# A change to a kernel

A Trainium2 kernel in Tile for eight cores. Each change is traced through the code before it is run; then its result is given, and at the end why.

## The inputs

From the reference program:

~~~python
kernel_name = 'mk_macaron_d1_jaxref_r8_64c3c9'
_drawn_inputs = setup_float32
def setup_float32(seed: int=0):
    np.random.seed(seed)
    _w = jnp.asarray
    def _L0_attn_setup():
        import jax, jax.numpy as jnp
        import numpy as np
        import math
        DIM = 128
        HEADS = 16
        DIM_K = DIM // HEADS
        SEQ = 256
        def _rope_tables(seq_len, dim):
            pos = jnp.arange(seq_len, dtype=jnp.float32)[:, None]
            freqs = jnp.exp(jnp.arange(0, dim, 2, dtype=jnp.float32) * (-math.log(10000.0) / dim))
            ang = pos * freqs
            return (jnp.cos(ang), jnp.sin(ang))
        def _apply_rope(x, cos, sin):
            even = x[..., ::2]
            odd = x[..., 1::2]
            return jnp.concatenate([even * cos - odd * sin, even * sin + odd * cos], axis=-1)
        key = jax.random.key(0)
        ks = jax.random.split(key, 6)
        B, S, D = (2, SEQ, DIM)
        scale = 1.0 / math.sqrt(D)
        return {'x': jax.random.normal(ks[0], (B, S, D), dtype=jnp.float32), 'wq': jax.random.normal(ks[1], (D, D), dtype=jnp.float32) * scale, 'wk': jax.random.normal(ks[2], (D, D), dtype=jnp.float32) * scale, 'wv': jax.random.normal(ks[3], (D, D), dtype=jnp.float32) * scale, 'wo_w': jax.random.normal(ks[4], (D, D), dtype=jnp.float32) * scale, 'wo_b': jax.random.normal(ks[5], (D,), dtype=jnp.float32) * 0.01}
    _L0_attn_in = _L0_attn_setup()
    def _L0_ffn_setup():
        import jax, jax.numpy as jnp
        import numpy as np
        E = 16
        K = 4
        B, S, H, I = (4, 128, 128, 256)
        key = jax.random.key(0)
        k0, k1, k2, k3 = jax.random.split(key, 4)
        scale = 0.02
        return {'hidden_states': jax.random.normal(k0, (B, S, H), jnp.float32), 'router_w': jax.random.normal(k1, (H, E), jnp.float32) * scale, 'router_b': jnp.zeros((E,), jnp.float32), 'w1': jax.random.normal(k2, (E, H, I), jnp.float32) * scale, 'b1': jnp.zeros((E, I), jnp.float32), 'w2': jax.random.normal(k3, (E, I, H), jnp.float32) * scale, 'b2': jnp.zeros((E, H), jnp.float32)}
    _L0_ffn_in = _L0_ffn_setup()
    _d = {'L0_attn_x': _L0_attn_in['x'], 'L0_attn_wq': _L0_attn_in['wq'], 'L0_attn_wk': _L0_attn_in['wk'], 'L0_attn_wv': _L0_attn_in['wv'], 'L0_attn_wo_w': _L0_attn_in['wo_w'], 'L0_attn_wo_b': _L0_attn_in['wo_b'], 'L0_ffn_router_w': _L0_ffn_in['router_w'], 'L0_ffn_router_b': _L0_ffn_in['router_b'], 'L0_ffn_w1': _L0_ffn_in['w1'], 'L0_ffn_b1': _L0_ffn_in['b1'], 'L0_ffn_w2': _L0_ffn_in['w2'], 'L0_ffn_b2': _L0_ffn_in['b2']}
    _x0 = _d['L0_attn_x']
    _d['L0_attn_x'] = jax.random.normal(jax.random.fold_in(jax.random.key(0), 1), (1, 2048, 128), dtype=_x0.dtype)
    del _x0
    return _d
def setup_float32(seed=0):
    import zlib
    import numpy as np
    out = dict(_drawn_inputs(seed))
    spreads = {'L0_ffn_router_b': (0.0, 0.1), 'L0_ffn_b1': (0.0, 0.8), 'L0_ffn_b2': (0.0, 0.1)}
    factors = {'L0_attn_wo_b': 4.698, 'L0_ffn_w1': 2.998, 'L0_ffn_w2': 2.694}
    for name, (base, spread) in spreads.items():
        noise = np.random.default_rng([zlib.crc32(name.encode()), seed]).standard_normal(out[name].shape)
        drawn = base * np.exp(spread * noise) if base else spread * noise
        out[name] = jnp.asarray(drawn.astype(out[name].dtype))
    for name, factor in factors.items():
        out[name] = (out[name] * factor).astype(out[name].dtype)
    return out
def setup_inputs():
    return {k: jnp.asarray(v).astype(jnp.bfloat16) for k, v in setup_float32(0).items()}
~~~

## The kernel

This version passes the check below. Parts that the changes do not touch are left out, as marked.

~~~python
import math
import numpy as np
import concourse.bass as bass
from concourse import mybir
BF = mybir.dt.bfloat16
F32 = mybir.dt.float32
U32 = mybir.dt.uint32
ALU = mybir.AluOpType
ACTF = mybir.ActivationFunctionType
AX = mybir.AxisListType
E, I, H = 16, 256, 128
NH, DK = 16, 8
KC = 128 + NH * 9
LIMIT = 70.0
GROUPS = [list(range(8))]
def input_shard_spec():
    return {"L0_attn_x": (None, ("core_a", "core_b", "hbm"), None)}
def _rope_table():
    pos = np.arange(2048, dtype=np.float32)[:, None]
    freqs = np.exp(np.arange(0, 128, 2, dtype=np.float32) * (-math.log(10000.0) / 128)).astype(np.float32)
    ang = (pos * freqs).astype(np.float32)
    cos, sin = np.cos(ang), np.sin(ang)
# ... lines 23 to 30 left out
def _consts():
    ident = np.eye(128, dtype=np.float32)
    mask = np.zeros((128, 4), np.float32)
    mask[np.arange(128), (np.arange(128) // 8) % 4] = 1.0
    iota = np.tile(np.arange(16, dtype=np.uint32), (128, 4)).view(np.float32)
    return np.concatenate([ident, mask, iota], axis=1)
def kernel(tc, ins, outs):
    nc = tc.nc
    ET = mybir.EngineType
# ... lines 40 to 43 left out
    with ExitStack() as ctx:
        P = ctx.enter_context(tc.sbuf_pool(name="persist", bufs=1))
        W = ctx.enter_context(tc.sbuf_pool(name="work", bufs=2))
        HB = ctx.enter_context(tc.sbuf_pool(name="hid", bufs=8))
        JB = ctx.enter_context(tc.sbuf_pool(name="hidj", bufs=4))
        SM = ctx.enter_context(tc.sbuf_pool(name="small", bufs=4))
        PB = ctx.enter_context(tc.sbuf_pool(name="probs", bufs=4))
        PSP = ctx.enter_context(tc.psum_pool(name="ps", bufs=1))
        count = [0]
        def bank(b, shape, nm, dt=F32):
            count[0] += 1
            return PSP.tile(shape, dt, name=f"{nm}_{count[0]}", offset=2048 * b)
        x_bf = P.tile([128, 2, H], BF, name="x_bf")
        cst = P.tile([128, 196], F32, name="cst")
        ident = cst[:, 0:128]
        maskj = cst[:, 128:132]
        iota4 = cst[:, 132:196].bitcast(U32).rearrange("p (j e) -> p j e", j=4)
        b1p = P.tile([128, I], BF, name="b1p")
        b1T = P.tile([128, 2, E], F32, name="b1T")
        ind = [P.tile([128, 4, 128], BF, name=f"ind{u}") for u in range(4)]
        warm = P.tile([128, 512], BF, name="warm")
        econ = P.tile([128, 3], F32, name="econ")
        nhalf = P.tile([128, 1], F32, name="nhalf")
        w1 = [P.tile([128, 4, I], BF, name=f"w1_{j}") for j in range(4)]
        w2 = [P.tile([128, 4, I], BF, name=f"w2_{j}") for j in range(4)]
        rw = P.tile([128, E], BF, name="rw")
        rwf = P.tile([128, E], F32, name="rwf")
        identb = P.tile([128, 128], BF, name="identb")
        maskT = P.tile([128, 4, 128], BF, name="maskT")
        rb = P.tile([128, E], BF, name="rb")
        b2r = P.tile([16, H], BF, name="b2r")
        wraw = P.tile([128, 4, 128], BF, name="wraw")
        wob = P.tile([128, H], BF, name="wob")
        rope = P.tile([128, 2, 256], F32, name="rope")
# ... lines 78 to 81 left out
        def load_w1(j, eng):
            eng.dma_start(out=w1[j][:], in_=ins["L0_ffn_w1"][4 * j:4 * j + 4, :, :].rearrange("e h i -> h e i"))
        def load_w2(j, eng):
            eng.dma_start(out=w2[j][:], in_=ins["L0_ffn_w2"][4 * j:4 * j + 4, :, :].rearrange("e (p c) h -> p e (c h)", c=2))
        def row(ap, n):
            return ap.rearrange("(o e) -> o e", o=1).broadcast_to([128, n])
# ... lines 88 to 107 left out
        nc.sync.dma_start(out=wob[:], in_=row(ins["L0_attn_wo_b"][:], H))
        def ind_copy(u):
            nc.scalar.copy(out=ind[u][:], in_=ident[:, 4 * u:4 * u + 4].unsqueeze(2).broadcast_to([128, 4, 128]))
        pool_pid = nc.gpsimd.partition_id()
        pool_slot = [(pool_pid + (i + 1)) % 8 for i in range(7)]
        def warm_up(n, b):
            wps = bank(b, [128, 512], "wps")
            for _ in range(n):
                nc.tensor.matmul(wps[:], lhsT=warm[:, 0:128], rhs=warm[:], start=True, stop=True)
        warm_up(6, 7)
        def ln_stats(src):
            st = SM.tile([128, 6], F32, tag="st", name="st")
            nc.vector.bn_stats(out=st[:], in_=src)
            mv = SM.tile([128, 2], F32, tag="mv", name="mv")
            nc.vector.bn_aggr(out=mv[:], in_=st[:])
            rs = SM.tile([128, 1], F32, tag="rs", name="rs")
            ve = SM.tile([128, 1], F32, tag="ve", name="ve")
            nc.vector.tensor_scalar_add(ve[:], mv[:, 1:2], 1e-5)
            nc.gpsimd.tensor_tensor(out=rs[:], in0=ve[:], in1=nhalf[:], op=ALU.pow)
            return mv, rs
        def ln_apply(src, dst, mv, rs):
            nc.vector.tensor_scalar(out=dst, in0=src, scalar1=mv[:, 0:1], scalar2=rs[:], op0=ALU.subtract, op1=ALU.mult)
        class Moe:
            def __init__(self, t, xs, nm, xT, ps, hps, pos, engs, share=(), merge=(4, 1)):
                self.share, self.merge = share, merge
                self.t, self.xs, self.nm = t, xs, f"{nm}{t}"
                self.ps, self.hps, self.pos = ps, hps, pos
                self.xTf_copy, self.c_copy = engs
                self.hT, self.hp, self.po, self.added, self.pooled = {}, {}, {}, 0, False
                self.xT = xT[:, t * 128:(t + 1) * 128]
                self.acc = [P.tile([128, H], F32, name=f"acc{self.nm}_{k}") for k in range(3)]
            def pre(self):
                mv, rs = ln_stats(self.xs)
                yield
                xn = W.tile([128, H], F32, tag="xn", name="xn")
                ln_apply(self.xs, xn[:], mv, rs)
                ch = bank(self.ps, [128, 512], "ch")
                pt, pl, pc, pb = ch[:, 0:128], ch[:, 128:144], ch[0:16, 144:272], ch[:, 272:400]
                nc.tensor.transpose(out=pt, in_=xn[:], identity=ident)
                nc.vector.tensor_copy(out=self.xT, in_=pt)
                xTf = W.tile([128, H], F32, tag="xTf", name="xTf")
                self.xTf_copy(out=xTf[:], in_=pt)
                yield
                nc.tensor.matmul(pl, lhsT=xTf[:], rhs=rwf[:], start=True, stop=True)
                lg = SM.tile([128, E], F32, tag="lg", name="lg")
                nc.vector.tensor_tensor(out=lg[:], in0=pl, in1=rb[:], op=ALU.add)
                for _ in self.weights(lg[:]):
                    pass
                yield
                nc.tensor.transpose(out=pc, in_=self.cw[:], identity=ident)
                cT = SM.tile([16, 128], BF, tag="cT", name="cT")
                self.c_copy(out=cT[:], in_=pc)
                yield
                nc.tensor.matmul(pb, lhsT=cT[:], rhs=b2r[:], start=True, stop=True)
                pbS = W.tile([128, H], F32, tag="pbS", name="pbS")
                self.c_copy(out=pbS[:], in_=pb)
                self.pool_add(pbS)
                yield
            def weights(self, lg):
                v8 = SM.tile([128, 8], F32, tag="v8", name="v8")
                nc.vector.max(out=v8[:], in_=lg)
                z = SM.tile([128, 3], F32, tag="z", name="z")
                nc.vector.tensor_tensor(out=z[:], in0=v8[:, 1:4], in1=v8[:, 0:1].broadcast_to([128, 3]), op=ALU.subtract)
                ez = P.tile([128, 4], F32, name=f"ez{self.nm}")
                nc.gpsimd.memset(ez[:, 0:1], 1.0)
                nc.gpsimd.tensor_tensor(out=ez[:, 1:4], in0=econ[:], in1=z[:], op=ALU.pow)
                i8 = SM.tile([128, 8], U32, tag="i8", name="i8")
                nc.vector.max_index(out=i8[:], in_max=v8[:], in_values=lg)
                eq = SM.tile([128, 4, E], F32, tag="eq", name="eq")
                nc.vector.tensor_tensor(out=eq[:], in0=iota4, in1=i8[:, 0:4].unsqueeze(2).broadcast_to([128, 4, E]), op=ALU.is_equal)
                yield
                ssum = SM.tile([128, 1], F32, tag="ssum", name="ssum")
                nc.vector.tensor_reduce(out=ssum[:], in_=ez[:], axis=AX.X, op=ALU.add)
                eqw = SM.tile([128, 4, E], F32, tag="eqw", name="eqw")
                nc.vector.tensor_tensor(out=eqw[:], in0=eq[:], in1=ez[:].unsqueeze(2).broadcast_to([128, 4, E]), op=ALU.mult)
                ri = SM.tile([128, 1], F32, tag="ri", name="ri")
                nc.vector.reciprocal(out=ri[:], in_=ssum[:])
                em = SM.tile([128, E], F32, tag="em", name="em")
                nc.vector.tensor_reduce(out=em[:], in_=eqw[:].rearrange("p j e -> p e j"), axis=AX.X, op=ALU.add)
                self.cw = P.tile([128, E], F32, name=f"cw{self.nm}")
                nc.vector.tensor_scalar(out=self.cw[:], in0=em[:], scalar1=ri[:], scalar2=0.5, op0=ALU.mult, op1=ALU.mult)
            def bias(self, u):
                hp = bank(self.hps[u], [128, 2, 4, 128], "hp")
                for c in range(2):
                    nc.tensor.matmul(hp[:, c, :, :], lhsT=b1p[:].rearrange("e (p c) -> e c p", c=2)[:, c, :],
                                     rhs=ind[u][:], start=True, stop=True, skip_group_check=True)
                self.hp[u] = hp
            def l1(self, u):
                if u not in self.hp:
                    self.bias(u)
                hp = self.hp.pop(u)
                for c in range(2):
                    for ee in range(4):
                        wt = w1[u][:, ee, :].rearrange("h (p c) -> h c p", c=2)
                        nc.tensor.matmul(hp[:, c, ee, :], lhsT=wt[:, c, :], rhs=self.xT, start=False, stop=True,
                                         skip_group_check=True)
                hT = HB.tile([128, 2, 4, 128], BF, tag="hT", name="hT")
                nc.scalar.activation(out=hT[:].rearrange("p c e n -> p (c e n)"), in_=hp[:].rearrange("p c e n -> p (c e n)"), func=ACTF.Gelu)
                self.hT[u] = [[hT[:, c, ee, :] for c in range(2)] for ee in range(4)]
            def l2(self, u):
                hT = self.hT.pop(u)
                po = bank(self.pos[u], [128, 4, H], "po")
                for ee in range(4):
                    for c in range(2):
                        nc.tensor.matmul(po[:, ee, :], lhsT=hT[ee][c], rhs=w2[u][:, ee, c * 128:(c + 1) * 128],
                                         start=(c == 0), stop=(c == 1))
                self.po[u] = {ee: po[:, ee, :] for ee in range(4)}
            def pool_add(self, what):
                acc = self.acc[2][:]
                nc.gpsimd.tensor_tensor(out=acc, in0=acc if self.pooled else self.xs, in1=what[:], op=ALU.add)
                self.pooled = True
            def by_pool(self, po, cw):
                tmp = W.tile([128, H], F32, tag="tmp", name="tmp")
                nc.scalar.activation(out=tmp[:], in_=po, func=ACTF.Copy, scale=cw)
                self.pool_add(tmp)
            def add(self, u):
                po = self.po.pop(u)
                self.added += 1
                for ee in po:
                    e = 4 * u + ee
                    cw = self.cw[:, e:e + 1]
                    if (u, ee) in self.share:
                        self.by_pool(po[ee], cw)
                        continue
                    acc = self.acc[ee % 2]
                    if self.added == 1 and ee < 2:
                        nc.vector.tensor_scalar(out=acc[:], in0=po[ee], scalar1=cw, scalar2=None, op0=ALU.mult)
                    else:
                        nc.vector.scalar_tensor_tensor(out=acc[:], in0=po[ee], scalar=cw, in1=acc[:],
                                                       op0=ALU.mult, op1=ALU.add)
                    if (self.added, ee) == self.merge:
                        nc.vector.tensor_tensor(out=acc[:], in0=acc[:], in1=self.acc[2][:], op=ALU.add)
            def add_last(self, u, y, other, send):
                po, (a, b, c) = self.po.pop(u), self.acc
                for ee, acc in ((0, a), (1, b), (2, a), (None, b), (3, a)):
                    if ee == 2:
                        other.final_sum(y[0][:])
                        send(0)
                    if ee is None:
                        nc.vector.tensor_tensor(out=b[:], in0=b[:], in1=c[:], op=ALU.add)
                    else:
                        nc.vector.scalar_tensor_tensor(out=acc[:], in0=po[ee], scalar=self.cw[:, 4 * u + ee:4 * u + ee + 1], in1=acc[:],
                                                       op0=ALU.mult, op1=ALU.add)
                self.final(y[1][:])
            def final(self, dst):
                nc.vector.tensor_tensor(out=dst, in0=self.acc[0][:], in1=self.acc[1][:], op=ALU.add)
        w1c = P.tile([128, E, I], BF, name="w1c")
        rwc = P.tile([128, E], BF, name="rwc")
        rw2 = P.tile([128, E], F32, name="rw2")
        xn2 = [P.tile([128, H], F32, name=f"xn2_{t}") for t in range(2)]
        c_dram = nc.dram_tensor("c_scratch", [E, 128], BF, kind="Internal")
        def fold_biases():
            nc.vector.tensor_tensor(out=rw2[:], in0=rwf[:], in1=rwc[:], op=ALU.subtract)
            nc.vector.tensor_copy(out=rw2[0:1, :], in_=rb[0:1, :])
            yield
            for j in range(4):
                for k in range(2):
                    w = w1[j][:, 2 * k:2 * k + 2, :]
                    nc.vector.tensor_tensor(out=w, in0=w, in1=w1c[:, 4 * j + 2 * k:4 * j + 2 * k + 2, :], op=ALU.subtract)
                nc.sync.dma_start(out=w1[j][0:1, :, :], in_=ins["L0_ffn_b1"][4 * j:4 * j + 4, :].rearrange("(o e) i -> o e i", o=1))
                yield
        class Moe2(Moe):
            def pre(self):
                mv, rs = ln_stats(self.xs)
                yield
                xn = xn2[self.t]
                ln_apply(self.xs[:, 1:H], xn[:, 1:H], mv, rs)
                ch = bank(self.ps, [128, 400], "ch")
                pt, pl, pc, pb = ch[:, 0:128], ch[:, 128:144], ch[0:16, 144:272], ch[:, 272:400]
                nc.tensor.transpose(out=pt, in_=xn[:], identity=ident)
                nc.vector.tensor_copy(out=self.xT, in_=pt)
                xTf = W.tile([128, H], F32, tag="xTf", name="xTf")
                self.xTf_copy(out=xTf[:], in_=pt)
                yield
                nc.tensor.matmul(pl, lhsT=xTf[:], rhs=rw2[:], start=True, stop=True)
                yield from self.weights(pl)
                yield
                nc.tensor.transpose(out=pc, in_=self.cw[:], identity=ident)
                self.cT = P.tile([16, 128], BF, name=f"cT2_{self.t}")
                self.c_copy(out=self.cT[:], in_=pc)
                if self.t == 1:
                    yield
                    nc.tensor.matmul(pb, lhsT=self.cT[:], rhs=b2r[:], start=True, stop=True)
                    pbS = W.tile([128, H], F32, tag="pbS", name="pbS")
                    act(out=pbS[:], in_=pb)
                    self.pool_add(pbS)
                else:
                    nc.sync.dma_start(out=c_dram[:, :], in_=self.cT[:])
                    self.cB = P.tile([128, E, 128], BF, name="cB")
                    nc.sync.dma_start(out=self.cB[:], in_=c_dram[:, :].rearrange("(o e) n -> o e n", o=1).broadcast_to([128, E, 128]))
                    yield
            def l1(self, u):
                hp = bank(self.hps[u], [128, 2, 4, 128], "hp")
                for c in range(2):
                    for ee in range(4):
                        wt = w1[u][:, ee, :].rearrange("h (p c) -> h c p", c=2)
                        nc.tensor.matmul(hp[:, c, ee, :], lhsT=wt[:, c, :], rhs=self.xT, start=True, stop=True)
                hT = HB.tile([128, 2, 4, 128], BF, tag="hT", name="hT")
                nc.scalar.activation(out=hT[:].rearrange("p c e n -> p (c e n)"), in_=hp[:].rearrange("p c e n -> p (c e n)"), func=ACTF.Gelu)
                self.hT[u] = hT
            def scale(self, u, eng, parts=range(2)):
                for i in parts:
                    h = self.hT[u][:, i, :, :]
                    eng.tensor_tensor(out=h, in0=h, in1=self.cB[:, 4 * u:4 * u + 4, :], op=ALU.mult)
            def l2_sum(self, u, first=False, last=False, chunks=(0, 1)):
                if first:
                    self.sum = bank(self.pos[0], [128, H], "posum")
                    nc.tensor.matmul(self.sum[:], lhsT=self.cT[:], rhs=b2r[:], start=True, stop=False)
                hT = self.hT[u]
                for c in chunks:
                    for ee in range(4):
                        nc.tensor.matmul(self.sum[:], lhsT=hT[:, c, ee, :], rhs=w2[u][:, ee, c * 128:(c + 1) * 128],
                                         start=False, stop=(last and c == 1 and ee == 3))
            def final_sum(self, dst):
                nc.vector.tensor_tensor(out=dst, in0=self.sum[:], in1=self.xs, op=ALU.add)
            def l2(self, u, shared=False):
                ees = [ee for ee in range(4) if ((u, ee) in self.share) == shared]
                po = bank((self.shared_bank if shared else self.pos)[u], [128, len(ees), H], "po")
                for i, ee in enumerate(ees):
                    for c in range(2):
                        nc.tensor.matmul(po[:, i, :], lhsT=self.hT[u][:, c, ee, :], rhs=w2[u][:, ee, c * 128:(c + 1) * 128],
                                         start=(c == 0), stop=(c == 1))
                    self.po.setdefault(u, {})[ee] = po[:, i, :]
            def add_shared(self, u):
                for ee in range(4):
                    if (u, ee) in self.share:
                        self.by_pool(self.po[u].pop(ee), self.cw[:, 4 * u + ee:4 * u + ee + 1])
        def joint(ms, xT, e, b):
            u, ee = e // 4, e % 4
            hp = bank(b, [128, 2, 256], "hj")
            hT = JB.tile([128, 2, 256], BF, tag="hj", name="hj")
            for c in range(2):
                nc.tensor.matmul(hp[:, c, :], lhsT=w1[u][:, ee, :].rearrange("h (p c) -> h c p", c=2)[:, c, :], rhs=xT[:], start=True, stop=True)
            for c in range(2):
                nc.scalar.activation(out=hT[:, c, :], in_=hp[:, c, :], func=ACTF.Gelu, bias=b1T[:, c, e:e + 1])
            for m in ms:
                m.hT.setdefault(u, []).append([hT[:, c, m.t * 128:(m.t + 1) * 128] for c in range(2)])
        def step(g, n=1):
            for _ in range(n):
                next(g, None)
        wT = P.tile([128, 6, 128], BF, name="wT")
        def prep_bias():
            pw = bank(5, [128, 2, 128], "pw", BF)
            for c in range(2):
                nc.tensor.transpose(out=pw[:, c, :], in_=b1p[:].rearrange("e (p c) -> e c p", c=2)[:, c, :], identity=identb[:])
            nc.scalar.copy(out=b1T[:], in_=pw[:, :, 0:E])
        def prep_weights(b):
            pw = bank(b, [128, 4, 128], "pw", BF)
            for i in range(4):
                nc.tensor.transpose(out=pw[:, i, :], in_=wraw[:, i, :], identity=identb[:])
            yield
            for i in range(2):
                pt = pw[:, i, :].rearrange("p (e two) -> p two e", two=2)
                nc.scalar.copy(out=wT[:, 2 * i, :].rearrange("p (two e) -> p two e", two=2), in_=pt)
                nc.scalar.mul(wT[:, 2 * i + 1, 0:64], pt[:, 1, :], -1.0)
                nc.scalar.copy(out=wT[:, 2 * i + 1, 64:128], in_=pt[:, 0, :])
            nc.scalar.copy(out=wT[:, 4:6, :], in_=pw[:, 2:4, :])
            yield
        x1 = [P.tile([128, H], F32, name=f"x1_{t}") for t in range(2)]
        kv_own = [P.tile([128, KC + 2 * t], BF, name=f"kv_own{t}") for t in range(2)]
        kv_rem = [P.tile([128, 8, KC + 2 * t], BF, name=f"kv_rem{t}") for t in range(2)]
        qmax = P.tile([NH, 1], F32, name="qmax")
        kv_ord = [[P.tile([128, KC], BF, name=f"kv_ord{t}_{i}") for i in range(7)] for t in range(2)]
        qm = [P.tile([128, 4, 128], BF, name=f"qm{t}") for t in range(2)]
        def heads(ap, d):
            return ap.rearrange("p (h d) -> p h d", h=NH)
        qTs = []
        hm = P.tile([128, NH], BF, name="hm")
        with nc.allow_low_precision("0 and 1"):
            nc.vector.tensor_reduce(out=hm[:], in_=heads(ident, 8), axis=AX.X, op=ALU.add)
        def norms(tiles, b, dst):
            sq = W.tile([128, 2, 128], BF, tag="sq", name="sq")
            for i in range(2):
                nc.vector.tensor_tensor(out=sq[:, i, :], in0=tiles[i][:, 0:128], in1=tiles[i][:, 0:128], op=ALU.mult)
            yield
            ps = bank(b, [NH, 256], "norms")
            nc.tensor.matmul(ps[:], lhsT=hm[:], rhs=sq[:].rearrange("p a b -> p (a b)"), start=True, stop=True)
            nc.vector.tensor_reduce(out=dst, in_=ps[:], axis=AX.X, op=ALU.max)
        def qkv(t, cc, qb):
            mv, rs = ln_stats(x1[t][:])
            xn = W.tile([128, H], BF, tag="xnb", name="xnb")
            ln_apply(x1[t][:], xn[:], mv, rs)
            pt = bank(qb[0], [128, 128], "qkvt", BF)[:]
            nc.tensor.transpose(out=pt, in_=xn[:], identity=identb[:])
            xT2 = W.tile([128, H], BF, tag="xT2", name="xT2")
            nc.vector.tensor_copy(out=xT2[:], in_=pt)
            yield
            pk = bank(qb[0], [128, 3, 128], "kps")
            for ab in range(2):
                nc.tensor.matmul(pk[:, ab, :], lhsT=wT[:, 2 + ab, :], rhs=xT2[:], start=True, stop=True)
            nc.tensor.matmul(pk[:, 2, :], lhsT=xT2[:], rhs=wT[:, 4, :], start=True, stop=True)
            t1 = W.tile([128, 2, 128], F32, tag="t1", name="t1")
            nc.vector.tensor_tensor(out=t1[:], in0=pk[:, 0:2, :], in1=rope[:, :, t * 128:(t + 1) * 128], op=ALU.mult)
            nc.vector.tensor_tensor(out=kv_own[t][:, 0:128], in0=t1[:, 0, :], in1=t1[:, 1, :], op=ALU.add)
            (act, dve)[t](out=heads(kv_own[t][:, 128:KC], 9)[:, :, 0:8], in_=heads(pk[:, 2, :], 8))
            def q_mm():
                pq = bank(qb[1], [128, 2, 128], "qps")
                for ab in range(2):
                    nc.tensor.matmul(pq[:, ab, :], lhsT=wT[:, ab, :], rhs=xT2[:], start=True, stop=True)
                return pq
            if t == 1:
                yield from norms([kv_own[0], kv_own[1]], qb[0], kv_own[1][0:NH, KC:KC + 1])
            if qb[1] != qb[0]:
                pq = q_mm()
            recv = cc.sems[t]
            inc = cc.remote_dma_broadcast_einops(kv_rem[t][:], kv_own[t][:], remote_sem=recv, repeat="R p f -> S p R f")
            cc.wait_inc(recv, inc, acquire=[kv_rem[t][:]])
            if qb[1] == qb[0]:
                yield
                pq = q_mm()
            t2 = W.tile([128, 2, 128], F32, tag="t2", name="t2")
            nc.vector.tensor_tensor(out=t2[:], in0=pq[:], in1=rope[:, :, t * 128:(t + 1) * 128], op=ALU.mult)
            qT = W.tile([128, 128], BF, tag="qT", name="qT")
            nc.vector.tensor_tensor(out=qT[:], in0=t2[:, 0, :], in1=t2[:, 1, :], op=ALU.add)
            nc.vector.tensor_tensor(out=qm[t][:], in0=qT[:].unsqueeze(1).broadcast_to([128, 4, 128]), in1=maskT[:], op=ALU.mult)
            qTs.append(qT)
            if t == 1:
                yield from norms(qTs, qb[0], qmax[:])
            yield
        def reorder(t):
            for i in range(7):
                nc.gpsimd.tensor_copy(out=kv_ord[t][i][:], in_=kv_rem[t][:, bass.ds(pool_slot[i], 1), 0:KC].rearrange("p o f -> p (o f)"))
        scale = 1.0 / math.sqrt(DK)
        att = [P.tile([128, H], BF, name=f"att{t}") for t in range(2)]
        x2 = [P.tile([128, H], F32, name=f"x2_{t}") for t in range(2)]
        xw = [P.tile([128, H], F32, name=f"xw_{t}") for t in range(2)]
        class Attn:
            groups, lag = [], []
            sizes = [2, 2] + 40 * [3] + [2, 2]
            turn = 0
            def __init__(self, qt):
                self.qt = qt
                self.pv = bank(3 + qt, [128, NH, 9], "pv")
                self.n = 0
            def feed(self, src):
                for g in range(4):
                    Attn.groups.append((self, src, g, self.n == 0, self.n == 63))
                    self.n += 1
                while Attn.turn < len(Attn.sizes) and len(Attn.groups) >= Attn.sizes[Attn.turn]:
                    Attn.score_tile()
            @staticmethod
            def score_tile():
# ... lines 450 to 456 left out
                pr = PB.tile([128, 12, 128], BF, tag="pr", name="pr")
                nc.scalar.activation(out=pr[:, 0:4 * n, :], in_=sc[:].rearrange("p a b c -> p (a b) c"), func=ACTF.Exp, scale=scale)
                def pv():
                    for i, (at, src, g, first, last) in enumerate(now):
                        for hh in range(4):
                            nc.tensor.matmul(at.pv[:, 4 * g + hh, :], lhsT=pr[:, 4 * i + hh, :], rhs=heads(src[:, 128:KC], 9)[:, 4 * g + hh, :],
                                             start=(first and hh == 0), stop=(last and hh == 3), skip_group_check=True)
# ... lines 464 to 467 left out
            def drain():
                while Attn.lag:
                    Attn.lag.pop(0)()
        FB = ctx.enter_context(tc.sbuf_pool(name="fallback", bufs=1))
        def safe_heads():
            kmax = FB.tile([NH, 1], F32, name="kmax")
            nc.vector.tensor_reduce(out=kmax[:], in_=kv_rem[1][0:NH, :, KC:KC + 1], axis=AX.XY, op=ALU.max)
            ok = FB.tile([NH, 1], F32, name="ok")
            nc.vector.tensor_scalar(out=ok[:], in0=kmax[:], scalar1=qmax[:], scalar2=(LIMIT / scale) ** 2, op0=ALU.mult, op1=ALU.is_lt)
            ones = FB.tile([NH, 128], F32, name="ones")
# ... lines 478 to 481 left out
            safe = FB.tile([128, 1], mybir.dt.int32, name="safe")
# ... lines 483 to 486 left out
        unsafe = FB.tile([128, 1], U32, name="unsafe")
        att_max = [FB.tile([128, H], BF, name=f"att_max{t}") for t in range(2)]
        q_dram = nc.dram_tensor("q_scratch", [2, 128, 128], BF, kind="Internal")
        k_dram = nc.dram_tensor("k_scratch", [128, 16, 128], BF, kind="Internal")
        w_dram = nc.dram_tensor("w_scratch", [128, 128], BF, kind="Internal")
        wo1 = P.tile([128, 128], BF, name="wo1")
        v_dram = nc.dram_tensor("v_scratch", [128, 16, 128], BF, kind="Internal")
        def fallback(srcs):
            dma = nc.sync.dma_start
            qn = []
            with nc.allow_non_contiguous_dma("a transpose through DRAM"):
                for t in range(2):
                    dma(out=q_dram[t, :, :], in_=qTs[t][:])
                    qb = FB.tile([128, 128], BF, name=f"fqb{t}")
                    dma(out=qb[:], in_=q_dram[t, :, :].rearrange("d q -> q d"))
                    qn.append(FB.tile([128, 128], F32, name=f"fq{t}"))
                    nc.vector.tensor_copy(out=qn[t][:], in_=qb[:])
                for i, src in enumerate(srcs):
                    dma(out=k_dram[:, i, :], in_=src[:, 0:128])
                    vc = FB.tile([128, 128], BF, tag="fvc", name="fvc")
                    nc.vector.tensor_copy(out=heads(vc[:], 8), in_=heads(src[:, 128:KC], 9)[:, :, 0:8])
                    dma(out=v_dram[:, i, :].rearrange("d k -> k d"), in_=vc[:])
            for h in range(NH):
                def row_bc(dram, d, out):
                    dma(out=out, in_=dram[8 * h + d:8 * h + d + 1, :, :].rearrange("o i k -> o (i k)").broadcast_to([128, 2048]))
                k_bc = FB.tile([128, 8, 2048], BF, tag="fbck", name="fbck")
                for d in range(8):
                    row_bc(k_dram, d, k_bc[:, d, :])
                for t in range(2):
                    sc = FB.tile([128, 2048], F32, tag="fsc", name="fsc")
# ... lines 517 to 522 left out
                    mx = FB.tile([128, 1], F32, tag="fmx", name="fmx")
# ... lines 524 to 527 left out
                    o = FB.tile([128, 10], F32, tag="fo", name="fo")
                    nc.vector.tensor_reduce(out=o[:, 8:9], in_=pr[:], axis=AX.X, op=ALU.add)
                    for d in range(8):
                        v_bc = FB.tile([128, 2048], BF, tag="fbcv", name="fbcv")
                        row_bc(v_dram, d, v_bc[:])
                        w = FB.tile([128, 2048], F32, tag="fw", name="fw")
# ... lines 534 to 538 left out
            bc = FB.tile([128, 128, 128], BF, tag="fbck", name="fbcw")
            dma(out=bc[:].rearrange("p a b -> p (a b)"), in_=w_dram[:, :].rearrange("(o d) e -> o (d e)", o=1).broadcast_to([128, 128 * 128]))
            am = FB.tile([128, H], F32, name="fam")
# ... lines 542 to 546 left out
        def post(qt, at):
            pv = at.pv
            rc = SM.tile([128, NH], F32, tag="rc", name="rc")
# ... lines 550 to 557 left out
            aT = W.tile([128, H], BF, tag="aT", name="aT")
# ... lines 559 to 563 left out
        ctx.enter_context(tc.manual_schedule(engines={ET.PE, ET.Activation, ET.Pool, ET.SP}))
        act, dve = nc.scalar.copy, nc.vector.tensor_copy
        xT = P.tile([128, 256], BF, name="xT_a")
        mA = Moe(0, x_bf[:, 0, :], "a", xT, 6, (0, 2, 4), (4, 5, 4, 6), (act, act), share=((1, 3), (2, 3)))
        mB = Moe(1, x_bf[:, 1, :], "a", xT, 7, (0, 2, 0), (3, 2, 7, 4), (act, dve))
        gA, gB = mA.pre(), mB.pre()
        both = (mA, mB)
        ind_copy(0)
        step(gA)
        step(gB)
        prep_bias()
        ind_copy(1)
        nc.scalar.copy(out=rwf[:], in_=rw[:])
        ind_copy(2)
        ind_copy(3)
        nc.gpsimd.tensor_copy(out=maskT[:], in_=maskj.unsqueeze(2).broadcast_to([128, 4, 128]))
        mA.bias(0)
        step(gA)
        step(gB)
        mA.l1(0)
        step(gA)
        mA.bias(1)
        mA.l1(1)
        step(gB)
        for t in range(2):
            nc.gpsimd.memset(kv_own[t][:, 128:], 1.0)
        for t in range(2):
            nc.gpsimd.memset(att_max[t][:], 0.0)
        for t in range(2):
            nc.gpsimd.memset(xn2[t][:, 0:1], 1.0)
        mA.l1(2)
        joint(both, xT, 12, 0)
        step(gA)
        joint(both, xT, 13, 1)
        joint(both, xT, 14, 2)
        joint(both, xT, 15, 3)
        mA.l2(0)
        mA.add(0)
        mA.l2(1)
        step(gA)
        mA.add(1)
        mB.l1(0)
        mA.l2(2)
        mA.add(2)
        step(gB)
        mA.l2(3)
        mA.add(3)
        mA.final(x1[0][:])
        mB.l1(1)
        step(gB)
        pw = prep_weights(5)
        step(pw)
        step(pw)
        mB.l1(2)
        with tc.collective(replica_groups=GROUPS, shared_outs=[kv_rem[0][:], kv_rem[1][:]], sems=2) as cc:
            qA, qB = qkv(0, cc, (6, 7)), qkv(1, cc, (4, 4))
            mB.l2(3)
            mB.l2(0)
            step(qA)
            mB.l2(1)
            step(qA)
            a0 = Attn(0)
            a0.feed(kv_own[0])
            mB.add(3)
            mB.l2(2)
            for u in (0, 1, 2):
                mB.add(u)
            reorder(0)
            mB.final(x1[1][:])
            for i in range(7):
                a0.feed(kv_ord[0][i])
                if i > 1:
                    step(qB)
            reorder(1)
# ... lines 638 to 659 left out
        xT = P.tile([128, 256], BF, name="xT_b")
        mA = Moe2(0, x2[0][:], "b", xT, 3, (2, 0, 5, 2), (7,), (dve, dve))
        mB = Moe2(1, x2[1][:], "b", xT, 4, (0, 2, 5, 0), (3, 2, 5, 0), (dve, act), share=((1, 2), (1, 3), (2, 3)))
        mB.shared_bank = (None, 6, 3)
        def rest(m, t, at):
            yield from post(t, at)
            for n, _ in enumerate(m.pre()):
                yield
# ... lines 668 to 674 left out
        for _ in rA:
# ... lines 676 to 678 left out
        y = [P.tile([128, H], BF, name=f"y{t}") for t in range(2)]
        yall = P.tile([128, 8, 2, H], BF, name="yall")
        ctx.enter_context(tc.manual_schedule(engines={ET.DVE}))
        with tc.collective(replica_groups=GROUPS, shared_outs=[yall[:]], sems=2) as cc:
            def send(t):
                inc = cc.remote_dma_broadcast_einops(yall[:, :, t, :], y[t][:], remote_sem=cc.sems[t], repeat="R p f -> S p R f")
                cc.wait_inc(cc.sems[t], inc, acquire=[yall[:, :, t, :]])
            pool, vec = nc.gpsimd, nc.vector
            step(rB)
# ... lines 688 to 730 left out
~~~

## The check

Each version is built for the chip and then run in the instruction-level simulator with its race detector on. The run must end, and the outputs must be finite and agree with the reference within bounds. A version can fail by a data race, a semaphore race, a deadlock, NaN or inf, wrong values, a read of memory that it has not written, or a refusal by the build. The simulator fills memory that was never written with NaN and refuses most reads of bytes that still belong to an earlier tile. Tile gives a tile its slot at its first write; tiles of one tag take their slots in the order in which the code first writes them, while other ready work may be reordered; a deadlock over slots is found when the kernel is built.

## Change 1, to the kernel above

~~~diff
--- before.py
+++ after.py
@@ -45,7 +45,6 @@
         P = ctx.enter_context(tc.sbuf_pool(name="persist", bufs=1))
         W = ctx.enter_context(tc.sbuf_pool(name="work", bufs=2))
         HB = ctx.enter_context(tc.sbuf_pool(name="hid", bufs=8))
-        JB = ctx.enter_context(tc.sbuf_pool(name="hidj", bufs=4))
         SM = ctx.enter_context(tc.sbuf_pool(name="small", bufs=4))
         PB = ctx.enter_context(tc.sbuf_pool(name="probs", bufs=4))
         PSP = ctx.enter_context(tc.psum_pool(name="ps", bufs=1))
@@ -59,7 +58,6 @@
         maskj = cst[:, 128:132]
         iota4 = cst[:, 132:196].bitcast(U32).rearrange("p (j e) -> p j e", j=4)
         b1p = P.tile([128, I], BF, name="b1p")
-        b1T = P.tile([128, 2, E], F32, name="b1T")
         ind = [P.tile([128, 4, 128], BF, name=f"ind{u}") for u in range(4)]
         warm = P.tile([128, 512], BF, name="warm")
         econ = P.tile([128, 3], F32, name="econ")
@@ -128,8 +126,8 @@
         def ln_apply(src, dst, mv, rs):
             nc.vector.tensor_scalar(out=dst, in0=src, scalar1=mv[:, 0:1], scalar2=rs[:], op0=ALU.subtract, op1=ALU.mult)
         class Moe:
-            def __init__(self, t, xs, nm, xT, ps, hps, pos, engs, share=(), merge=(4, 1)):
-                self.share, self.merge = share, merge
+            def __init__(self, t, xs, nm, xT, ps, hps, pos, engs, share=()):
+                self.share = share
                 self.t, self.xs, self.nm = t, xs, f"{nm}{t}"
                 self.ps, self.hps, self.pos = ps, hps, pos
                 self.xTf_copy, self.c_copy = engs
@@ -141,6 +139,7 @@
                 yield
                 xn = W.tile([128, H], F32, tag="xn", name="xn")
                 ln_apply(self.xs, xn[:], mv, rs)
+                yield
                 ch = bank(self.ps, [128, 512], "ch")
                 pt, pl, pc, pb = ch[:, 0:128], ch[:, 128:144], ch[0:16, 144:272], ch[:, 272:400]
                 nc.tensor.transpose(out=pt, in_=xn[:], identity=ident)
@@ -151,8 +150,7 @@
                 nc.tensor.matmul(pl, lhsT=xTf[:], rhs=rwf[:], start=True, stop=True)
                 lg = SM.tile([128, E], F32, tag="lg", name="lg")
                 nc.vector.tensor_tensor(out=lg[:], in0=pl, in1=rb[:], op=ALU.add)
-                for _ in self.weights(lg[:]):
-                    pass
+                yield from self.weights(lg[:])
                 yield
                 nc.tensor.transpose(out=pc, in_=self.cw[:], identity=ident)
                 cT = SM.tile([16, 128], BF, tag="cT", name="cT")
@@ -203,13 +201,13 @@
                                          skip_group_check=True)
                 hT = HB.tile([128, 2, 4, 128], BF, tag="hT", name="hT")
                 nc.scalar.activation(out=hT[:].rearrange("p c e n -> p (c e n)"), in_=hp[:].rearrange("p c e n -> p (c e n)"), func=ACTF.Gelu)
-                self.hT[u] = [[hT[:, c, ee, :] for c in range(2)] for ee in range(4)]
+                self.hT[u] = hT
             def l2(self, u):
                 hT = self.hT.pop(u)
                 po = bank(self.pos[u], [128, 4, H], "po")
                 for ee in range(4):
                     for c in range(2):
-                        nc.tensor.matmul(po[:, ee, :], lhsT=hT[ee][c], rhs=w2[u][:, ee, c * 128:(c + 1) * 128],
+                        nc.tensor.matmul(po[:, ee, :], lhsT=hT[:, c, ee, :], rhs=w2[u][:, ee, c * 128:(c + 1) * 128],
                                          start=(c == 0), stop=(c == 1))
                 self.po[u] = {ee: po[:, ee, :] for ee in range(4)}
             def pool_add(self, what):
@@ -220,23 +218,27 @@
                 tmp = W.tile([128, H], F32, tag="tmp", name="tmp")
                 nc.scalar.activation(out=tmp[:], in_=po, func=ACTF.Copy, scale=cw)
                 self.pool_add(tmp)
-            def add(self, u):
-                po = self.po.pop(u)
-                self.added += 1
-                for ee in po:
-                    e = 4 * u + ee
+            def add(self, u, ees=range(4)):
+                po = self.po[u]
+                for ee in ees:
+                    if ee not in po:
+                        continue
+                    p, e = po.pop(ee), 4 * u + ee
                     cw = self.cw[:, e:e + 1]
                     if (u, ee) in self.share:
-                        self.by_pool(po[ee], cw)
+                        self.by_pool(p, cw)
                         continue
-                    acc = self.acc[ee % 2]
-                    if self.added == 1 and ee < 2:
-                        nc.vector.tensor_scalar(out=acc[:], in0=po[ee], scalar1=cw, scalar2=None, op0=ALU.mult)
+                    acc = self.acc[self.added % 2]
+                    if self.added < 2:
+                        nc.vector.tensor_scalar(out=acc[:], in0=p, scalar1=cw, scalar2=None, op0=ALU.mult)
                     else:
-                        nc.vector.scalar_tensor_tensor(out=acc[:], in0=po[ee], scalar=cw, in1=acc[:],
+                        nc.vector.scalar_tensor_tensor(out=acc[:], in0=p, scalar=cw, in1=acc[:],
                                                        op0=ALU.mult, op1=ALU.add)
-                    if (self.added, ee) == self.merge:
-                        nc.vector.tensor_tensor(out=acc[:], in0=acc[:], in1=self.acc[2][:], op=ALU.add)
+                    self.added += 1
+            def merge(self):
+                acc = self.acc[self.added % 2]
+                nc.vector.tensor_tensor(out=acc[:], in0=acc[:], in1=self.acc[2][:], op=ALU.add)
+                self.added += 1
             def add_last(self, u, y, other, send):
                 po, (a, b, c) = self.po.pop(u), self.acc
                 for ee, acc in ((0, a), (1, b), (2, a), (None, b), (3, a)):
@@ -332,37 +334,24 @@
                 for ee in range(4):
                     if (u, ee) in self.share:
                         self.by_pool(self.po[u].pop(ee), self.cw[:, 4 * u + ee:4 * u + ee + 1])
-        def joint(ms, xT, e, b):
-            u, ee = e // 4, e % 4
-            hp = bank(b, [128, 2, 256], "hj")
-            hT = JB.tile([128, 2, 256], BF, tag="hj", name="hj")
-            for c in range(2):
-                nc.tensor.matmul(hp[:, c, :], lhsT=w1[u][:, ee, :].rearrange("h (p c) -> h c p", c=2)[:, c, :], rhs=xT[:], start=True, stop=True)
-            for c in range(2):
-                nc.scalar.activation(out=hT[:, c, :], in_=hp[:, c, :], func=ACTF.Gelu, bias=b1T[:, c, e:e + 1])
-            for m in ms:
-                m.hT.setdefault(u, []).append([hT[:, c, m.t * 128:(m.t + 1) * 128] for c in range(2)])
         def step(g, n=1):
             for _ in range(n):
                 next(g, None)
         wT = P.tile([128, 6, 128], BF, name="wT")
-        def prep_bias():
-            pw = bank(5, [128, 2, 128], "pw", BF)
-            for c in range(2):
-                nc.tensor.transpose(out=pw[:, c, :], in_=b1p[:].rearrange("e (p c) -> e c p", c=2)[:, c, :], identity=identb[:])
-            nc.scalar.copy(out=b1T[:], in_=pw[:, :, 0:E])
         def prep_weights(b):
             pw = bank(b, [128, 4, 128], "pw", BF)
             for i in range(4):
                 nc.tensor.transpose(out=pw[:, i, :], in_=wraw[:, i, :], identity=identb[:])
-            yield
             for i in range(2):
                 pt = pw[:, i, :].rearrange("p (e two) -> p two e", two=2)
-                nc.scalar.copy(out=wT[:, 2 * i, :].rearrange("p (two e) -> p two e", two=2), in_=pt)
-                nc.scalar.mul(wT[:, 2 * i + 1, 0:64], pt[:, 1, :], -1.0)
-                nc.scalar.copy(out=wT[:, 2 * i + 1, 64:128], in_=pt[:, 0, :])
-            nc.scalar.copy(out=wT[:, 4:6, :], in_=pw[:, 2:4, :])
-            yield
+                copy = (act, dve)[i]
+                copy(out=wT[:, 2 * i, :].rearrange("p (two e) -> p two e", two=2), in_=pt)
+                if i:
+                    nc.vector.tensor_scalar(out=wT[:, 2 * i + 1, 0:64], in0=pt[:, 1, :], scalar1=-1.0, scalar2=None, op0=ALU.mult)
+                else:
+                    nc.scalar.mul(wT[:, 2 * i + 1, 0:64], pt[:, 1, :], -1.0)
+                copy(out=wT[:, 2 * i + 1, 64:128], in_=pt[:, 0, :])
+            nc.vector.tensor_copy(out=wT[:, 4:6, :], in_=pw[:, 2:4, :])
         x1 = [P.tile([128, H], F32, name=f"x1_{t}") for t in range(2)]
         kv_own = [P.tile([128, KC + 2 * t], BF, name=f"kv_own{t}") for t in range(2)]
         kv_rem = [P.tile([128, 8, KC + 2 * t], BF, name=f"kv_rem{t}") for t in range(2)]
@@ -385,6 +374,7 @@
             nc.vector.tensor_reduce(out=dst, in_=ps[:], axis=AX.X, op=ALU.max)
         def qkv(t, cc, qb):
             mv, rs = ln_stats(x1[t][:])
+            yield
             xn = W.tile([128, H], BF, tag="xnb", name="xnb")
             ln_apply(x1[t][:], xn[:], mv, rs)
             pt = bank(qb[0], [128, 128], "qkvt", BF)[:]
@@ -395,20 +385,20 @@
             pk = bank(qb[0], [128, 3, 128], "kps")
             for ab in range(2):
                 nc.tensor.matmul(pk[:, ab, :], lhsT=wT[:, 2 + ab, :], rhs=xT2[:], start=True, stop=True)
+            def q_mm():
+                pq = bank(qb[1], [128, 2, 128], "qps")
+                for ab in range(2):
+                    nc.tensor.matmul(pq[:, ab, :], lhsT=wT[:, ab, :], rhs=xT2[:], start=True, stop=True)
+                return pq
+            if qb[1] != qb[0]:
+                pq = q_mm()
             nc.tensor.matmul(pk[:, 2, :], lhsT=xT2[:], rhs=wT[:, 4, :], start=True, stop=True)
             t1 = W.tile([128, 2, 128], F32, tag="t1", name="t1")
             nc.vector.tensor_tensor(out=t1[:], in0=pk[:, 0:2, :], in1=rope[:, :, t * 128:(t + 1) * 128], op=ALU.mult)
             nc.vector.tensor_tensor(out=kv_own[t][:, 0:128], in0=t1[:, 0, :], in1=t1[:, 1, :], op=ALU.add)
             (act, dve)[t](out=heads(kv_own[t][:, 128:KC], 9)[:, :, 0:8], in_=heads(pk[:, 2, :], 8))
-            def q_mm():
-                pq = bank(qb[1], [128, 2, 128], "qps")
-                for ab in range(2):
-                    nc.tensor.matmul(pq[:, ab, :], lhsT=wT[:, ab, :], rhs=xT2[:], start=True, stop=True)
-                return pq
             if t == 1:
                 yield from norms([kv_own[0], kv_own[1]], qb[0], kv_own[1][0:NH, KC:KC + 1])
-            if qb[1] != qb[0]:
-                pq = q_mm()
             recv = cc.sems[t]
             inc = cc.remote_dma_broadcast_einops(kv_rem[t][:], kv_own[t][:], remote_sem=recv, repeat="R p f -> S p R f")
             cc.wait_inc(recv, inc, acquire=[kv_rem[t][:]])
@@ -562,79 +552,82 @@
             nc.vector.tensor_tensor(out=x2[qt][:], in0=po, in1=xw[qt][:], op=ALU.add)
             yield
         ctx.enter_context(tc.manual_schedule(engines={ET.PE, ET.Activation, ET.Pool, ET.SP}))
-        act, dve = nc.scalar.copy, nc.vector.tensor_copy
+        act, dve, pcopy = nc.scalar.copy, nc.vector.tensor_copy, nc.gpsimd.tensor_copy
         xT = P.tile([128, 256], BF, name="xT_a")
-        mA = Moe(0, x_bf[:, 0, :], "a", xT, 6, (0, 2, 4), (4, 5, 4, 6), (act, act), share=((1, 3), (2, 3)))
-        mB = Moe(1, x_bf[:, 1, :], "a", xT, 7, (0, 2, 0), (3, 2, 7, 4), (act, dve))
+        mA = Moe(0, x_bf[:, 0, :], "a", xT, 6, (0, 2, 4, 0), (7, 3, 7, 6), (act, act), share=((0, 3), (1, 3), (2, 3)))
+        mB = Moe(1, x_bf[:, 1, :], "a", xT, 2, (4, 0, 4, 0), (7, 3, 2, 4), (act, dve))
         gA, gB = mA.pre(), mB.pre()
-        both = (mA, mB)
-        ind_copy(0)
-        step(gA)
-        step(gB)
-        prep_bias()
-        ind_copy(1)
-        nc.scalar.copy(out=rwf[:], in_=rw[:])
-        ind_copy(2)
-        ind_copy(3)
-        nc.gpsimd.tensor_copy(out=maskT[:], in_=maskj.unsqueeze(2).broadcast_to([128, 4, 128]))
-        mA.bias(0)
-        step(gA)
-        step(gB)
-        mA.l1(0)
-        step(gA)
-        mA.bias(1)
-        mA.l1(1)
-        step(gB)
-        for t in range(2):
-            nc.gpsimd.memset(kv_own[t][:, 128:], 1.0)
-        for t in range(2):
-            nc.gpsimd.memset(att_max[t][:], 0.0)
-        for t in range(2):
-            nc.gpsimd.memset(xn2[t][:, 0:1], 1.0)
-        mA.l1(2)
-        joint(both, xT, 12, 0)
-        step(gA)
-        joint(both, xT, 13, 1)
-        joint(both, xT, 14, 2)
-        joint(both, xT, 15, 3)
-        mA.l2(0)
-        mA.add(0)
-        mA.l2(1)
-        step(gA)
-        mA.add(1)
-        mB.l1(0)
-        mA.l2(2)
-        mA.add(2)
-        step(gB)
-        mA.l2(3)
-        mA.add(3)
-        mA.final(x1[0][:])
-        mB.l1(1)
-        step(gB)
-        pw = prep_weights(5)
-        step(pw)
-        step(pw)
-        mB.l1(2)
-        with tc.collective(replica_groups=GROUPS, shared_outs=[kv_rem[0][:], kv_rem[1][:]], sems=2) as cc:
-            qA, qB = qkv(0, cc, (6, 7)), qkv(1, cc, (4, 4))
-            mB.l2(3)
-            mB.l2(0)
-            step(qA)
-            mB.l2(1)
-            step(qA)
-            a0 = Attn(0)
-            a0.feed(kv_own[0])
-            mB.add(3)
-            mB.l2(2)
-            for u in (0, 1, 2):
-                mB.add(u)
-            reorder(0)
-            mB.final(x1[1][:])
-            for i in range(7):
-                a0.feed(kv_ord[0][i])
-                if i > 1:
+        with tc.manual_schedule(engines={ET.DVE}):
+            ind_copy(0)
+            step(gA)
+            step(gB)
+            ind_copy(1)
+            nc.scalar.copy(out=rwf[:], in_=rw[:])
+            for u in (2, 3):
+                pcopy(out=ind[u][:], in_=ident[:, 4 * u:4 * u + 4].unsqueeze(2).broadcast_to([128, 4, 128]))
+            mA.bias(0)
+            step(gA)
+            step(gB)
+            step(gA)
+            mA.bias(1)
+            prep_weights(7)
+            mA.l1(0)
+            mA.bias(2)
+            step(gA)
+            mA.l1(1)
+            mA.l1(2)
+            step(gA)
+            pcopy(out=maskT[:], in_=maskj.unsqueeze(2).broadcast_to([128, 4, 128]))
+            mA.l2(0)
+            step(gB)
+            mA.add(0, (0, 1, 2))
+            mA.l1(3)
+            step(gA)
+            mA.l2(1)
+            mA.add(0)
+            mA.add(1, (0, 1, 2))
+            mB.l1(0)
+            step(gA)
+            mA.add(1)
+            mA.l2(2)
+            mA.add(2)
+            mA.l2(3)
+            mA.add(3)
+            mA.merge()
+            for t in range(2):
+                nc.gpsimd.memset(kv_own[t][:, 128:], 1.0)
+            mA.final(x1[0][:])
+            with tc.collective(replica_groups=GROUPS, shared_outs=[kv_rem[0][:], kv_rem[1][:]], sems=2) as cc:
+                qA, qB = qkv(0, cc, (6, 5)), qkv(1, cc, (4, 4))
+                mB.l1(1)
+                mB.l2(0)
+                step(qA)
+                step(gB)
+                mB.l1(2)
+                step(qA)
+                mB.l2(1)
+                step(gB)
+                mB.l1(3)
+                step(qA)
+                mB.l2(2)
+                a0 = Attn(0)
+                a0.feed(kv_own[0])
+                step(gB)
+                for t in range(2):
+                    nc.gpsimd.memset(att_max[t][:], 0.0)
+                for t in range(2):
+                    nc.gpsimd.memset(xn2[t][:, 0:1], 1.0)
+                mB.l2(3)
+                step(gB)
+                for u in (1, 0, 2, 3):
+                    mB.add(u)
+                mB.merge()
+                reorder(0)
+                mB.final(x1[1][:])
+                for i in range(7):
+                    a0.feed(kv_ord[0][i])
                     step(qB)
-            reorder(1)
+                reorder(1)
         nc.gpsimd.tensor_copy(out=wo1[:], in_=wT[:, 5, :])
         nc.gpsimd.memset(w1c[:, 0, 0:1], 0.0)
         nc.sync.dma_start(out=w1c[:], in_=ins["L0_ffn_w1"][:, 0, :].rearrange("(o e) i -> o e i", o=1).broadcast_to([128, E, I]))
~~~

### Trace

1. The hunks in order.
 - Pool `hidj`, `b1T`, `joint` and `prep_bias` go.
 - `Moe.__init__` loses `merge`; a method `merge` appears.
 - `Moe.pre` gains a `yield` after `ln_apply` and uses `yield from self.weights(...)`.
 - `hT` is now stored as a tile.
 - `add` takes `ees`, pops single terms, and picks the accumulator by the parity of `added`.
 - `prep_weights` becomes a plain function, split between ACT and DVE.
 - `qkv` gains a yield, and `q_mm` moves ahead of the third `pk` matmul.
 - The phase-one schedule is rewritten under `manual_schedule(engines={ET.DVE})`, with new banks: A `ps` 6, `hps` (0,2,4,0), `pos` (7,3,7,6); B `ps` 2, `hps` (4,0,4,0), `pos` (7,3,2,4); `qkv` banks (6,5) and (4,4).

2. Do removed names leave dangling uses? `b1T` was written only in `prep_bias` and read only in `joint`, and both go. Calls to `joint` and `prep_weights` in the printed schedule are replaced. Expert group 3 now uses `l1(3)`, with `hps` of length 4 for both. Printed lines hold no stale use.

3. Does the new `add` sum every term once? For mA, `share` is (0,3), (1,3), (2,3). `add(0,(0,1,2))` takes `added` 0, 1, 2: acc0 is written, acc1 is written, acc0 accumulates. The later `add(0)` finds only ee 3 and sends it to `by_pool`. `add(1,(0,1,2))` brings `added` to 6, `add(2)` to 9 and `add(3)` to 13. `merge()` then adds `acc[2]` into acc1, and `final` adds acc0 and acc1. That is 13 vector terms and 3 pooled ones, with `pbS` and `xs` in `acc[2]`: 16 experts. For mB, 16 vector terms leave `added` at 16; `merge` uses acc0. The count is right. In phase two `add_last` merges `c` itself, so the lost automatic merge is not missed in printed lines.

4. `prep_weights(7)`: ACT and DVE both read bank 7, and the Trainium skill's PSUM page calls two engines in one bank × quadrant a collision. Both readers touch one tile, `pw`, and Tile serializes same-bank pairs within a tensor. The DVE reads bf16 from PSUM, which that page allows, and writes SBUF. `wT[:, 0]` to `wT[:, 4]` are written before `qkv` reads them. Closed.

5. New Pool copies of `ind[2]` and `ind[3]` read `ident` in SBUF and write SBUF, so no PSUM operand reaches Pool. `mA.bias(2)` and `bias(3)` come later in the code. Closed.

6. Yields of `Moe.pre`, counted by hand. Step 1 ends after `ln_stats`. Step 2 ends after `ln_apply`. Step 3 allocates `ch`, transposes, and copies `xT` and `xTf`. Step 4 runs `pl`, `lg` and `weights` up to its one inner yield. Step 5 ends with `cw`. Step 6 transposes into `pc` and copies `cT`. Step 7 runs the `pb` matmul, `pbS` and `pool_add`. So `ch` is accessed in steps 3 to 7.

7. mA's banks in code order.
 - `bias(0)` in 0,1; `ch` in 6; `bias(1)` in 2,3; `pw` in 7; `bias(2)` in 4,5.
 - `l2(0)` takes bank 7 after the `pw` readers.
 - `l1(3)` takes 0,1 after the Gelu of group 0.
 - `l2(1)` takes bank 3 after the Gelu of group 1.
 - `l2(2)` takes bank 7 after both `add(0)` calls.
 - `l2(3)` takes bank 6 after `step(gA)` number seven, which precedes `mA.add(1)`.
 Each old tile's last access is earlier in the code. `cw` exists from gA's step five, before the first `add`. Closed for mA.

8. mB's banks in the same way. `step(gB)` calls: one before `ind_copy(1)`; two after `mA.bias(0)`; three after `mA.l2(0)`; four after `mB.l2(0)` and a `step(qA)`; five after `mB.l2(1)`; six after `a0.feed(kv_own[0])`; seven after `mB.l2(3)`. B's `ch` is `bank(2, [128, 512])`, 2048 bytes, the whole of bank 2, first written at call three, when the Gelu on A's banks 2,3 is already in the code. Its entry is clean. `mB.l1(0)` in 4,5, `l1(1)` in 0,1, `l1(2)` in 4,5, `l1(3)` in 0,1 each follow the Gelu of the former holder.

9. Question: who holds bank 2 when `mB.l2(2)` writes? `pos[2]` is 2, so `po = bank(2, [128, 4, H])`, again 2048 bytes. The code order is:
 - `step(gB)` number five, `mB.l1(3)`, `step(qA)`, `mB.l2(2)`;
 - `a0 = Attn(0)`, `a0.feed(kv_own[0])`, then `step(gB)` number six: `nc.tensor.transpose(out=pc, ...)` into `ch[0:16, 144:272]`;
 - `mB.l2(3)`, then `step(gB)` number seven: `nc.tensor.matmul(pb, ...)` into `ch[:, 272:400]` and the copy to `pbS`.
 Both later steps access the `ch` tile already occupying bank 2.

10. Can anything let them pass each other? `po` gets its place at its first write, the first matmul of `l2(2)`, and needs `ch` released. A release depends on all accessors of `ch`, among them the `pc` transpose and the `pb` matmul. Those are PE instructions, and PE is in the outer `manual_schedule`, so PE takes `l2(2)` first. `l2(2)` waits on `ch`, and `ch` waits on a transpose queued behind `l2(2)`. That is a cycle on every schedule. There is no second slot: pool `ps` has `bufs=1`, and the offset is fixed at 2048 × 2.

11. Might step 10 misjudge which generator owns `ch`? The constructor is `Moe(1, x_bf[:, 1, :], "a", xT, 2, (4, 0, 4, 0), (7, 3, 2, 4), ...)`; by the signature the 2 is `ps`. In the version before, `ps` was 7 for mB, and the last `step(gB)` came before `mB.l2(2)` took bank 7, so no overlap arose. The reading stands. Were both tiles allowed at once, `pc` would overwrite columns 144 to 271 of live `po` data, so no alternative is harmless.

12. Remaining places. `qkv(0)` needs three steps now and gets three before `a0.feed`, so `qm[0]` is written; `pq` in bank 5 follows the Gelu of `mB.l1(2)`. `pv` takes bank 3 while `po` of group 1 waits for `mB.add(1)`; the lag lines in `score_tile` are left out, so this stays undecided. `qkv(1)` gets seven calls for its yields, with bank 4 after `mB.add(3)`.

13. Weighing. The accumulator sums, the weight preparation and mA's banks hold. The bank 2 cycle between `ch` of mB and `po` of `mB.l2(2)` does not depend on timing and is met when slots are assigned, ahead of any run. The forecast is a deadlock found at the build.

Verdict before the run: it deadlocks (chance of passing: 4 in 100).

### Result

The version deadlocked.

~~~text
concourse.bass_interp.DeadlockException: Deadlock detected!
Tile po_22_558 (needed by I-559, InstMatmult from kernel.py::210) is waiting for a slot of tag 'offset=4096 bytes=2048 bufs=1 align_bytes=32' of pool 'ps' (bufs=1); all of that tag's slots are held by ch_8_351.
If the tiles on a line above must be live at the same time, raise bufs= for their tag or give some of them another tag.
If tiles on the same bytes must be live at the same time, give one of them other bytes, for example with offset= or a larger ring window.
Core 0, ins I-560, InstMatmult from kernel.py::210 deadlocked waiting for instruction I-559, InstMatmult from kernel.py::210 to start in instruction I-560
Core 0, ins I-561, InstMatmult from kernel.py::210 deadlocked waiting for instruction I-560, InstMatmult from kernel.py::210 to start in instruction I-561
Core 0, ins I-565, InstMatmult from kernel.py::210 deadlocked waiting for instruction I-560, InstMatmult from kernels/tile_own_c
~~~

## Trying a fix

Steps 9 and 10 found it: `po_22_558`, first written by I-559 in `mB.l2(2)`, wants `offset=4096`, bank 2, held by `ch_8_351`. A repair must issue gB's sixth and seventh steps before `mB.l2(2)`, which also frees DVE's queue for `mB.add(1)`, unlike a bank swap.

~~~diff
--- before.py
+++ after.py
@@ -610,8 +610,9 @@
                 mB.l1(3)
                 step(qA)
+                step(gB)
+                step(gB)
                 mB.l2(2)
                 a0 = Attn(0)
                 a0.feed(kv_own[0])
-                step(gB)
                 for t in range(2):
                     nc.gpsimd.memset(att_max[t][:], 0.0)
@@ -619,5 +620,4 @@
                     nc.gpsimd.memset(xn2[t][:, 0:1], 1.0)
                 mB.l2(3)
-                step(gB)
                 for u in (1, 0, 2, 3):
                     mB.add(u)
~~~

All accesses of mB's `ch` now precede `mB.l2(2)`, so bank 2 can be released. gB still gets seven steps, with `cw` made in the fifth. If a left-out score or PV write inside `a0.feed` waits for bank 3 or 7, the DVE additions that free it no longer wait for a later PE transpose. The banks in the left-out score lines and faults past the first deadlock remain the risk, judged moderate to small. Chance of passing: 83 in 100.

The patched version passed the check.

The pass confirms that the bank 2 cycle is gone and that no second fault shows; the patched version was not run on a chip. It cures the fault. It gives up the order that the change wrote, with `mB.l2(2)` and the first feed ahead of gB's last two steps; with `ch` and this `po` both in bank 2 that order could never run. "A repair must issue" is too strong: a bank that is free at `mB.l2(2)` would also break this cycle. Bank 4 for group 2 alone would not do. `mB.l2(3)` takes bank 4 and would wait for `mB.add(2)`, which stands on DVE behind the copy to `pbS`, and that copy waits for a `pb` matmul queued on PE behind `mB.l2(3)`. Group 3 would need another bank too, and which banks stay free there depends on the left-out score lines. The gain for `mB.add(1)` rests on left-out lines, untested alone.

## Why change 1 failed

A tile at a fixed offset keeps its slot until all its accessors are done, and a manually ordered engine cannot take a later accessor ahead of the instruction that waits. PE's order comes from the outer `manual_schedule`. Before the change, `mB.l2(2)` also wanted the bank of its `ch`, but both remaining `step(gB)` calls stood ahead of it.

On a chip. The build stops while the instructions are being ordered, so no program exists and nothing reaches a chip.

The trace in hindsight. The forecast was right, and steps 9 and 10 decided it. Step 12 left open whether `pv` can take bank 3 while `po` of `mB.l2(1)` waits for `mB.add(1)`. The patched version passes with `pos[1]` still 3, which settles that doubt for its own order. It says nothing of the failing order, where the sixth and seventh `step(gB)` still stood between the feed and that addition. The accumulator counts of step 3, 13 plus 3 and 16, hold on recount.

To carry over. When a change moves generator steps or reassigns banks in a manually ordered kernel, list for each fixed-offset tile every access still to come, those in its generator included, and check that none of them stands behind the first write of the next tile on those bytes, either in the same engine's queue or through something it waits for.
